# A change to a kernel

A Trainium2 kernel in Tile for eight cores. Each change is traced through the code before it is run; then its result is given, and at the end why.

## The inputs

From the reference program:

~~~python
kernel_name = 'mk_seq_postln_d1_jaxref_r4_0bc02e'
~~~

The reference program's inputs, by name, type and shape, before any split over the cores:

~~~text
L0_attn_x: bfloat16 [2, 2048, 256]
L0_attn_Wq: bfloat16 [1024, 256]
L0_attn_Wk: bfloat16 [1024, 256]
L0_attn_Wv: bfloat16 [1024, 256]
L0_attn_Wo: bfloat16 [256, 1024]
L0_attn_Wg: bfloat16 [16, 256]
L0_attn_Wb: bfloat16 [16, 256]
L0_attn_cq_w: bfloat16 [1024, 1, 4]
L0_attn_cq_b: bfloat16 [1024]
L0_attn_ck_w: bfloat16 [1024, 1, 4]
L0_attn_ck_b: bfloat16 [1024]
L0_attn_cv_w: bfloat16 [1024, 1, 4]
L0_attn_cv_b: bfloat16 [1024]
L0_ffn_gate_w: bfloat16 [64, 256]
L0_ffn_gate_b: bfloat16 [64]
L0_ffn_w1: bfloat16 [64, 176, 256]
L0_ffn_w2: bfloat16 [64, 256, 176]
L0_ffn_w3: bfloat16 [64, 176, 256]
L0_ffn_ws1: bfloat16 [352, 256]
L0_ffn_ws2: bfloat16 [256, 352]
L0_ffn_ws3: bfloat16 [352, 256]
~~~

## The kernel

This version passes the check below. Parts that the changes do not touch are left out, as marked.

~~~python
from concourse import mybir
import concourse.bass as bass
import concourse.tile as tile
F16, F32, BF = mybir.dt.float16, mybir.dt.float32, mybir.dt.bfloat16
I32, U32, I16, U16 = mybir.dt.int32, mybir.dt.uint32, mybir.dt.int16, mybir.dt.uint16
AF = mybir.ActivationFunctionType
ALU = mybir.AluOpType
AX = mybir.AxisListType
DBG = None
GROUPS = [list(range(8))]
NW, NCW = 4, 4
NEG = -60000.0
def input_shard_spec():
    g4 = ("core_b", "hbm")
    g8 = ("core_a", "core_b", "hbm")
    return {
        "L0_attn_Wq": (g4, None), "L0_attn_Wk": (g4, None), "L0_attn_Wv": (g4, None),
        "L0_attn_Wg": (g4, None), "L0_attn_Wb": (g4, None),
        "L0_attn_cq_w": (g4, None, None), "L0_attn_ck_w": (g4, None, None), "L0_attn_cv_w": (g4, None, None),
        "L0_attn_cq_b": (g4,), "L0_attn_ck_b": (g4,), "L0_attn_cv_b": (g4,),
        "L0_ffn_w1": (g8, None, None), "L0_ffn_w2": (g8, None, None), "L0_ffn_w3": (g8, None, None),
    }
def bc(ap, axis, n):
    u = ap.unsqueeze(axis)
    shape = list(u.shape)
    shape[axis] = n
    return u.to_broadcast(shape)
def eo(ap, s, which):
    nd = len(ap.shape)
    if nd == 2:
        return ap.rearrange("p (j two s) -> p j two s", two=2, s=s)[:, :, which, :]
    return ap.rearrange("p h (j two s) -> p h j two s", two=2, s=s)[:, :, :, which, :]
def kernel(tc: tile.TileContext, ins: dict, outs: list) -> None:
    from contextlib import ExitStack
    nc = tc.nc
    V, S, G, T, SY = nc.vector, nc.scalar, nc.gpsimd, nc.tensor, nc.sync
    ins = {k: v[tuple(slice(None) for _ in v.shape)] for k, v in ins.items()}
    x = ins["L0_attn_x"]
    pid = nc.partition_id()
    es = ExitStack()
    with es:
        cst = es.enter_context(tc.tile_pool(name="cst", bufs=1))
# ... lines 43 to 46 left out
        psp = esQ.enter_context(tc.tile_pool(name="psp", bufs=3, space=bass.MemoryType.PSUM))
        esP = ExitStack()
        esA.enter_context(esP)
        def ps(shape, dt=F32):
            return psp.tile(shape, dt, name="ps", tag="ps")
        def dump(name, ap_tile, shape, dt):
            if DBG is not None:
                t = nc.dram_tensor("dbg_" + name, shape, dt)
                SY.dma_start(out=t[:], in_=ap_tile)
        ET = mybir.EngineType
        prep = esP.enter_context(tc.tile_pool(name="prep", bufs=1))
        ms = ExitStack()
        ms.enter_context(tc.manual_schedule(engines={ET.PE, ET.Activation, ET.DVE, ET.Pool, ET.SP}))
        xT = cst.tile([128, 2, 16 + 2048], BF, name="xT")
        xloc = x[bass.ds(pid // 4, 1)].rearrange("o t d -> (o t) d")
        cw, WT = {}, {}
        for n in ("k", "v", "q"):
            WT[n] = prep.tile([128, 2, 256], BF, name="WT" + n)
            cw[n] = prep.tile([128, 256, 4], BF, name="cw" + n)
        def load_cw(n):
            S.dma_start(out=cw[n][:].rearrange("p c j -> p (c j)"),
                        in_=ins[f"L0_attn_c{n}_w"].rearrange("c o j -> (o c j)").partition_broadcast(128))
        def load_w(n):
            SY.dma_start_transpose(out=WT[n][:], in_=ins["L0_attn_W" + n][:, :])
        def load_x(i):
            SY.dma_start_transpose(out=xT[:, :, 16 + i * 512:16 + (i + 1) * 512], in_=xloc[i * 512:(i + 1) * 512, :])
        wgb = cst.tile([8, 256], BF, name="wgb")
        kvb = cst.tile([128, 512], BF, name="kvb")
        qb = cst.tile([128, 2], BF, name="qb")
# ... lines 76 to 82 left out
        S.dma_start(out=wgb[0:4, :], in_=ins["L0_attn_Wg"][:, :])
        S.dma_start(out=wgb[4:8, :], in_=ins["L0_attn_Wb"][:, :])
        S.dma_start(out=kvb[0:1, 0:256], in_=ins["L0_attn_ck_b"].unsqueeze(0))
        S.dma_start(out=kvb[0:1, 256:512], in_=ins["L0_attn_cv_b"].unsqueeze(0))
# ... lines 87 to 91 left out
        dif = cst.tile([128, 128], I32, name="dif")
        G.iota(dif[:], pattern=[[1, 128]], base=0, channel_multiplier=-1)
        ones32 = cst.tile([128, 128], F32, name="ones32")
        V.memset(ones32[:], 1.0)
        warm = cst.tile([128, 1], F32, name="warm")
        S.activation(warm[:], ones32[:, 0:1], AF.Exp)
        onesb = cst.tile([128, 128], BF, name="onesb")
        V.memset(onesb[:], 1.0)
        mneg = cst.tile([128, 512], F16, name="mneg")
        V.memset(mneg[:], 0.0)
        for r in range(2):
            for q in range(2):
                m = mneg[:, r * 256 + q * 128:r * 256 + (q + 1) * 128]
                G.affine_select(m, m, pattern=[[1, 128]], compare_op=ALU.is_ge, fill=NEG, base=q - 1, channel_multiplier=-1)
        m0T = cst.tile([128, 128], F16, name="m0T")
        V.memset(m0T[:], 0.0)
        m0v = m0T[:].rearrange("p (j two) -> p j two", two=2)[:, :, 1]
        G.affine_select(m0v, m0v, pattern=[[2, 64]], compare_op=ALU.not_equal, fill=-1.0, base=0, channel_multiplier=-1)
        ident = cst.tile([128, 128], F16, name="ident")
        V.tensor_scalar(ident[:], dif[:], 0.0, None, ALU.is_equal)
        identb = cst.tile([128, 128], BF, name="identb")
        V.tensor_copy(identb[:], ident[:])
        tri = cst.tile([128, 128], F32, name="tri")
        V.tensor_scalar(tri[:], dif[:], 0.0, None, ALU.is_ge)
        E = cst.tile([128, 64], F16, name="E")
        V.tensor_scalar(E[:], dif[:, 0:64], -64.0, None, ALU.is_equal)
        V.tensor_tensor(E[:], E[:], ident[:, 0:64], ALU.add)
        E0 = cst.tile([128, 64], F16, name="E0")
        V.tensor_copy(E0[:], E[:])
        lm = cst.tile([128, 7, 64], F16, name="lm")
        V.memset(lm[:], -1.0)
        Pt = [None] * 7
        for l in range(1, 7):
            Pt[l] = cst.tile([128, 2, 4, 128], F16, name=f"Pt{l}")
            if l < 3:
                V.memset(Pt[l][:], 0.0)
        Wkv = cst.tile([128, 4, 2, 512], F16, name="Wkv")
        Wq = cst.tile([128, 4, 2, 256], F16, name="Wq")
        def cb(n, j):
            return bc(cw[n][:, :, j], 1, 2)
        for j in range(4):
            V.tensor_tensor(Wkv[:, j, :, 0:256], WT["k"][:], cb("k", j), ALU.mult)
        for j in range(4):
            (G if j % 2 else V).tensor_tensor(Wkv[:, j, :, 256:512], WT["v"][:], cb("v", j), ALU.mult)
        wgbT = cst.tile([128, 2, 8], BF, name="wgbT")
        pt = ps([128, 2, 8], BF)
        for k in range(2):
            T.transpose(pt[:, k, :], wgb[:, k * 128:(k + 1) * 128], identb[0:8, 0:8])
        V.tensor_copy(wgbT[:], pt[:])
        pz = ps([128, 16, 8])
        for n in range(16):
            for k in range(2):
                T.matmul(pz[:, n, :], lhsT=xT[:, k, 16 + n * 128:16 + (n + 1) * 128], rhs=wgbT[:, k, :], start=(k == 0), stop=(k == 1))
        z = cst.tile([128, 16, 8], F32, name="z")
        V.tensor_copy(z[:], pz[:])
        az = cst.tile([128, 16, 8], F32, name="az")
# ... lines 148 to 152 left out
        for j in range(4):
            (G if j % 2 else V).tensor_tensor(Wq[:, j, :, :], WT["q"][:], cb("q", j), ALU.mult)
        qb32 = cst.tile([128, 2], F32, name="qb32")
        V.tensor_scalar(qb32[:], qb[:], 0.125, None, ALU.mult)
        V.tensor_tensor(z[:], z[:], az[:], ALU.subtract)
        g = cst.tile([128, 16, 4], F32, name="g")
        V.tensor_scalar(g[:], z[:, :, 0:4], -100.0, None, ALU.max)
        lnb = cst.tile([128, 16, 4], F32, name="lnb")
# ... lines 161 to 166 left out
        bt = cst.tile([128, 64], F32, name="bt")
        S.activation(bt[:], lnb2, AF.Exp)
        Gc = cst.tile([128, 64], F32, name="Gc")
        V.tensor_copy(Gc[:], pG[:, 0, :])
        hl = cst.tile([128, 2, 128], F16, name="hl")
        Gm = cst.tile([128, 64], F32, name="Gm")
        V.tensor_tensor(Gm[:], pG[:, 0, :], g2, ALU.subtract)
        V.tensor_copy(hl[:, 1, 0:64], Gc[:])
        RA = cst.tile([128, 64], F32, name="RA")
# ... lines 176 to 178 left out
        kt = cst.tile([128, 64], F32, name="kt")
        V.tensor_tensor(kt[:], pG[:, 1, :], Gc[:], ALU.subtract)
        V.tensor_tensor(hl[:, 0, 64:128], RA[:], hl[:, 0, 0:64], ALU.subtract)
        RT = cst.tile([128, 256], F16, name="RT")
# ... lines 183 to 186 left out
        bgx = cst.tile([128, 64], F32, name="bgx")
# ... lines 188 to 190 left out
        nGc = cst.tile([128, 64], F32, name="nGc")
        V.tensor_scalar(nGc[:], Gc[:], -1.0, None, ALU.mult)
        for l in range(1, 7):
            s = 1 << l
            J = 64 // s
            m = lm[:, l, :]
            G.affine_select(m, m, pattern=[[-2 * s, J], [0, s]], compare_op=ALU.is_ge, fill=0.0, base=-s, channel_multiplier=1)
            G.affine_select(m, m, pattern=[[2 * s, J], [0, s]], compare_op=ALU.is_ge, fill=0.0, base=2 * s - 1, channel_multiplier=-1)
        NM = 4
        Mblk = [cst.tile([128, 2, 128], F16, name=f"Mblk{i}") for i in range(NM)]
        Sblk = [cst.tile([128, 2, 128], F16, name=f"Sblk{i}") for i in range(NM)]
# ... lines 202 to 207 left out
        xres = cst.tile([128, NW, 256], BF, name="xres")
        for b in range(2):
            src = x[b].rearrange("(w s a) d -> s a w d", w=NW, s=8)[bass.ds(pid, 1)]
            SY.dma_start(out=xres[b * 64:(b + 1) * 64, :, :], in_=src.rearrange("o a w d -> (o a) w d"))
        gwTb = cst.tile([128, 2, 64], BF, name="gwTb")
        SY.dma_start_transpose(out=gwTb[:], in_=ins["L0_ffn_gate_w"][:, :])
        WoT = cst.tile([128, 8, 256], BF, name="WoT")
        SY.dma_start_transpose(out=WoT[:], in_=ins["L0_attn_Wo"][:, :])
        w1T = cst.tile([128, 2, 1408], BF, name="w1T")
        SY.dma_start_transpose(out=w1T[:], in_=ins["L0_ffn_w1"].rearrange("e i d -> (e i) d"))
        w3T = cst.tile([128, 2, 1408], BF, name="w3T")
        SY.dma_start_transpose(out=w3T[:], in_=ins["L0_ffn_w3"].rearrange("e i d -> (e i) d"))
        ws1T = cst.tile([128, 2, 352], BF, name="ws1T")
        SY.dma_start_transpose(out=ws1T[:], in_=ins["L0_ffn_ws1"][:, :])
        ws3T = cst.tile([128, 2, 352], BF, name="ws3T")
        SY.dma_start_transpose(out=ws3T[:], in_=ins["L0_ffn_ws3"][:, :])
        gbb = cst.tile([128, 64], BF, name="gbb")
        SY.dma_start(out=gbb[:], in_=ins["L0_ffn_gate_b"].partition_broadcast(128))
        w2n = cst.tile([128, 8, 2, 176], BF, name="w2n")
        for e in range(8):
            SY.dma_start(out=w2n[:, e], in_=ins["L0_ffn_w2"][e].rearrange("(t p) i -> p t i", p=128))
        ws2n = cst.tile([128, 2, 352], BF, name="ws2n")
        SY.dma_start(out=ws2n[:], in_=ins["L0_ffn_ws2"].rearrange("(t p) i -> p t i", p=128))
        gwT = cst.tile([128, 2, 64], F32, name="gwT")
        gb32 = cst.tile([128, 64], F32, name="gb32")
        iof = cst.tile([128, 128], F32, name="iof")
        ident32 = cst.tile([128, 128], F32, name="ident32")
        w2T = cst.tile([88, 8, 2, 256], BF, name="w2T")
        ws2T = cst.tile([88, 4, 256], BF, name="ws2T")
        iop = cst.tile([128, 1], F32, name="iop")
        tri2 = cst.tile([128, 130], F16, name="tri2")
        BO = cst.tile([128, 128], F16, name="BO")
        BT = cst.tile([128, 128], F16, name="BT")
        iop4 = cst.tile([128, 1], F32, name="iop4")
        RH = cst.tile([128, 2, 2, 130], F16, name="RH")
        rb_i = cst.tile([128, 1], I32, name="rb_i")
        rt = cst.tile([128, 2], I32, name="rt")
        rb0 = cst.tile([128, 1], F32, name="rb0")
# ... lines 246 to 256 left out
            V.tensor_tensor(BT[:], BT[:], BO[:], ALU.mult)
            V.tensor_scalar(iop4[:], iop[:], 4032.0, None, ALU.add)
            G.iota(rb_i[:], pattern=[[1, 1]], base=0, channel_multiplier=1)
            V.tensor_scalar(rt[:, 0:1], rb_i[:], 7, 9, ALU.bitwise_and, ALU.logical_shift_left)
            V.tensor_scalar(rt[:, 1:2], rb_i[:], 24, 4, ALU.bitwise_and, ALU.logical_shift_left)
            V.tensor_tensor(rb0[:], rt[:, 0:1], rt[:, 1:2], ALU.add)
            V.memset(RH[:, :, :, 129:130], 1.0)
            for hf in range(2):
                V.tensor_copy(RH[:, hf, 0, 128:129], rb0[:])
                V.tensor_scalar(RH[:, hf, 1, 128:129], rb0[:], 64.0, None, ALU.add)
            yield
        def moe_consts():
            V.tensor_copy(ident32[:], ident[:])
            V.tensor_copy(gwT[:], gwTb[:])
            V.tensor_copy(gb32[:], gbb[:])
            G.iota(iof[:], pattern=[[1, 128]], base=0, channel_multiplier=0, allow_small_or_imprecise_dtypes=True)
            for e in range(8):
                pw = ps([88, 2, 256], BF)
                for ih in range(2):
                    for t in range(2):
                        T.transpose(pw[:, ih, t * 128:(t + 1) * 128], w2n[:, e, t, ih * 88:(ih + 1) * 88], identb[:])
                S.copy(w2T[:, e], pw[:])
                yield
            pw = ps([88, 4, 256], BF)
            for ih in range(4):
                for t in range(2):
                    T.transpose(pw[:, ih, t * 128:(t + 1) * 128], ws2n[:, t, ih * 88:(ih + 1) * 88], identb[:])
            S.copy(ws2T[:], pw[:])
            yield
            yield from route_consts()
        zero = cst.tile([128, 768], F16, name="zero")
        acc = [nc.dram_tensor(f"acc{i}", [4224, 256], F16) for i in range(2)]
        def clear_acc():
            V.memset(zero[:], 0.0)
            for i in range(2):
                for k in range(11):
                    SY.dma_start(out=acc[i][k * 384:(k + 1) * 384, :].rearrange("(p r) c -> p (r c)", p=128), in_=zero[:])
        x1tab = nc.dram_tensor("x1tab", [8, NW, 128, 256], F16)
        x1h = cst.tile([128, NW, 256], F16, name="x1h")
        x1T = cst.tile([128, NW, 2, 128], F16, name="x1T")
        MW = cst.tile([128, 8, NW, 16], F16, name="MW")
        MR = cst.tile([128, 8, NW, 16], F16, name="MR")
        x1all = cst.tile([128, NW, 256], F32, name="x1all")
        esP.close()
        psk = esQ.enter_context(tc.tile_pool(name="psk", bufs=1, space=bass.MemoryType.PSUM))
        psy = esQ.enter_context(tc.tile_pool(name="psy", bufs=2, space=bass.MemoryType.PSUM))
        wk = esA.enter_context(tc.tile_pool(name="wk", bufs=2, reuse_waits="tile"))
        ck = esA.enter_context(tc.tile_pool(name="ck", bufs=6, reuse_waits="tile"))
        sm = esA.enter_context(tc.tile_pool(name="sm", bufs=2, reuse_waits="tile"))
        def rsqrt(xt, shape, nm, iters=3):
            y = sm.tile(shape, F32, name=nm + "y", tag=nm + "y")
            t = sm.tile(shape, F32, name=nm + "t", tag=nm + "t")
            V.tensor_scalar(t[:].bitcast(I32), xt.bitcast(I32), 1, None, ALU.arith_shift_right)
            V.tensor_scalar(y[:].bitcast(I32), t[:].bitcast(I32), -1.0, float(0x5F3759DF), ALU.mult, ALU.add)
            for _ in range(iters):
                V.scalar_tensor_tensor(t[:], y[:], -0.5, y[:], ALU.mult, ALU.mult)
                V.tensor_tensor(t[:], t[:], xt, ALU.mult)
                V.scalar_tensor_tensor(y[:], t[:], 1.5, y[:], ALU.add, ALU.mult)
            return y
        bg = []
        bgk = []
        def fill(k=1):
            for _ in range(k):
                for q in (bgk, bg):
                    if q:
                        gen = q.pop(0)
                        if next(gen, "done") != "done":
                            q.append(gen)
        def rsqrt_steps(xt, y, t, iters):
            V.tensor_scalar(t[:].bitcast(I32), xt.bitcast(I32), 1, None, ALU.arith_shift_right)
            yield
            V.tensor_scalar(y[:].bitcast(I32), t[:].bitcast(I32), -1.0, float(0x5F3759DF), ALU.mult, ALU.add)
            yield
            for _ in range(iters):
                V.scalar_tensor_tensor(t[:], y[:], -0.5, y[:], ALU.mult, ALU.mult)
                yield
                V.tensor_tensor(t[:], t[:], xt, ALU.mult)
                yield
                V.scalar_tensor_tensor(y[:], t[:], 1.5, y[:], ALU.add, ALU.mult)
                yield
        st_ = {}
        OTw = {}
        def project(n):
            u0 = n * 4
            t = st_[n] = {}
            pk = psk.tile([128, 512], F32, name="pk")
            def mm(j):
                for k in range(2):
                    o = 16 + n * 128 - 3 + j
                    T.matmul(pk[:], lhsT=xT[:, k, o:o + 128], rhs=Wkv[:, j, k, :], start=False, stop=(j == 3 and k == 1))
            T.matmul(pk[:], lhsT=onesb[:], rhs=kvb[:], start=True, stop=False)
            mm(0)
            yield
            mm(1)
            yield
            mm(2)
            mm(3)
            rv = ck.tile([128, 4, 128], F16, name="rv")
            kraw = sm.tile([128, 4, 64], F32, name="kraw")
            sq = sm.tile([128, 4, 64], F32, name="sq")
            n2 = sm.tile([128, 4], F32, name="n2")
            rs = sm.tile([128, 4], F32, name="rs")
            rt_ = sm.tile([128, 4], F32, name="rt_")
            S.activation(sq[:].rearrange("p h d -> p (h d)"), pk[:, 0:256], AF.Square)
            S.copy(kraw[:].rearrange("p h d -> p (h d)"), pk[:, 0:256])
            yield
            V.tensor_reduce(n2[:], sq[:], axis=AX.X, op=ALU.add)
            V.tensor_tensor(rv[:, :, 0:64], pk[:, 256:512].rearrange("p (h d) -> p h d", h=4),
                            bc(bt[:, u0:u0 + 4], 2, 64), ALU.mult)
            def norm():
                V.tensor_scalar(n2[:], n2[:], 1e-24, None, ALU.max)
                yield
                yield from rsqrt_steps(n2[:], rs, rt_, 2)
                t["rs"] = rs
            bgk.append(norm())
            pq = ps([128, 2, 128])
            qT = ck.tile([128, 2, 128], F16, name="qT")
            def mq(r):
                for j in range(4):
                    for k in range(2):
                        o = 16 + n * 128 - 3 + j
                        T.matmul(pq[:, r, :], lhsT=Wq[:, j, k, r * 128:(r + 1) * 128], rhs=xT[:, k, o:o + 128],
                                 start=(j == 0 and k == 0), stop=(j == 3 and k == 1))
            mq(0)
            yield
            mq(1)
            for r in range(2):
                S.activation(qT[:, r, :], pq[:, r, :], AF.Identity, bias=qb32[:, r:r + 1], scale=0.125)
            Er = sm.tile([128, 4, 64], F16, name="Er")
            G.tensor_copy(Er[:], bc(E[:, u0:u0 + 4], 2, 64))
            t.update(rv=rv, kraw=kraw, qT=qT, Er=Er)
            yield
        def scores(n):
            u0 = n * 4
            t = st_[n]
            qT, Er, rv = t["qT"], t["Er"], t["rv"]
            kh = ck.tile([128, 4, 64], F16, name="kh", bufs=3)
            ktl = ck.tile([128, 4, 64], F16, name="ktl")
            while "rs" not in t:
                fill()
            V.tensor_tensor(kh[:], t["kraw"][:], bc(t["rs"][:], 2, 64), ALU.mult)
            fill()
            G.tensor_tensor(rv[:, :, 64:128], kh[:], bc(bgx[:, u0:u0 + 4], 2, 64), ALU.mult)
            G.tensor_tensor(ktl[:], kh[:], bc(kt[:, u0:u0 + 4], 2, 64), ALU.mult)
            t["ktl"] = ktl
            eg = sm.tile([128, 2, 128], F16, name="eg")
# ... lines 403 to 410 left out
            KTc = ck.tile([128, 2, 128], F16, name="KTc", bufs=3)
            S.copy(KTc[:], pT[:])
            ab = ck.tile([128, 4, 256], F16, name="ab")
            Ds, pkqs = [], []
            def args(par):
                pa = ps([128, 2, 256])
                D = sm.tile([128, 2, 256], F32, name="D")
                T.matmul(pa[:].rearrange("p r t -> p (r t)"), lhsT=ident[:], rhs=mneg[:], start=True, stop=False)
                for r in range(2):
                    u = u0 + 2 * r + par
                    T.matmul(pa[:, r, :], lhsT=E[:, u:u + 1].to_broadcast([128, 128]), rhs=RT[:], start=False, stop=(r == 1))
                for r in range(2):
                    u = u0 + 2 * r + par
                    S.activation(D[:, r, :], pa[:, r, :], AF.Exp, bias=nGc[:, u:u + 1])
                return D
            def prods(par, D):
                pkq = ps([128, 2, 256])
                hs = slice(par * 64, par * 64 + 64)
                for r in range(2):
                    T.matmul(pkq[:, r, 0:128], lhsT=KTc[hs, r, :], rhs=KTc[hs, r, :], start=True, stop=True)
                    T.matmul(pkq[:, r, 128:256], lhsT=KTc[hs, r, :], rhs=qT[hs, r, :], start=True, stop=True)
                V.tensor_tensor(ab[:, par * 2:par * 2 + 2, :], D[:], pkq[:], ALU.mult)
                fill()
            D0 = args(0)
            yield
            prods(0, D0)
            D1 = args(1)
            yield
            prods(1, D1)
            yield
            y0 = sm.tile([128, 4, 128], F16, name="y0")
            yc = ck.tile([128, 4, 128], F16, name="yc", bufs=4)
            xc = ck.tile([128, 4, 128], F16, name="xc", bufs=3)
            G.tensor_tensor(y0[:], ab[:, :, 0:128], bc(m0T[:], 1, 4), ALU.mult)
            G.tensor_tensor(yc[:], y0[:], bc(ident[:], 1, 4), ALU.add)
            qd = ck.tile([128, 2, 128], F16, name="qd")
            G.tensor_tensor(qd[:], qT[:], eg[:], ALU.mult)
            dg = ck.tile([128, 2, 64], F16, name="dg")
            G.tensor_tensor(dg[:], bc(E0[:], 1, 2), eg[:, :, 127:128].to_broadcast([128, 2, 64]), ALU.mult)
            yield
            t.update(ab=ab, qd=qd, dg=dg, Y=yc, X=xc)
            yield
        def invert(n):
            t = st_[n]
            ab, yc, xc = t["ab"], t["Y"], t["X"]
            V.transpose(xc[:].rearrange("p h t -> p (h t)"), yc[:].rearrange("p h t -> p (h t)"))
            fill()
            yield
            for l in range(1, 7):
                s = 1 << l
                pX = psy.tile([128, 4, 64], F32, name="pX")
                for h in range(4):
                    T.matmul(pX[:, h, :], lhsT=ab[:, h, 0:128], rhs=eo(xc[:, h, :], s, 0), start=True, stop=True)
                P = Pt[l][:, n % 2]
                V.tensor_tensor(eo(P, s, 0), pX[:].rearrange("p h (j s) -> p h j s", s=s),
                                bc(lm[:, l, :], 1, 4).rearrange("p h (j s) -> p h j s", s=s), ALU.mult)
                fill()
                yield
                if l < 6:
                    for h in range(4):
                        T.matmul(pX[:, h, :], lhsT=yc[:, h, :], rhs=eo(P[:, h, :], s, 0), start=True, stop=True)
                    if l < 5:
                        V.tensor_tensor(eo(xc[:], s, 0), pX[:].rearrange("p h (j s) -> p h j s", s=s), eo(xc[:], s, 0), ALU.add)
                        fill()
                pY = psy.tile([128, 4, 64], F32, name="pY")
                if l < 5:
                    T.matmul(pY[:].rearrange("p h (j s) -> p h j s", s=s), lhsT=ident[:], rhs=eo(yc[:], s, 1), start=True, stop=False)
                for h in range(4):
                    T.matmul(pY[:, h, :], lhsT=P[:, h, :], rhs=eo(yc[:, h, :], s, 1), start=(l >= 5), stop=(l >= 5 or h == 3))
                if l < 5:
                    S.copy(eo(yc[:], s, 1), pY[:].rearrange("p h (j s) -> p h j s", s=s))
                else:
                    for q in range(64 // s):
                        ev, od = slice(2 * q * s, (2 * q + 1) * s), slice((2 * q + 1) * s, (2 * q + 2) * s)
                        if l == 5:
                            S.copy(xc[od, :, ev], pX[od, :, q * s:(q + 1) * s])
                        S.copy(yc[ev, :, od], pY[ev, :, q * s:(q + 1) * s])
                yield
        def back(n):
            w, c = n // NCW, n % NCW
            t = st_[n]
            ab, Y, rv, ktl = t["ab"], t["Y"], t["rv"], t["ktl"]
            if c == 0:
                OTw[w] = wk.tile([128, 2, 512], F16, name="OT")
            OT = OTw[w]
            pU = ps([128, 4, 128])
            for r in range(2):
                for par in range(2):
                    T.matmul(pU[:, 2 * r + par, :], lhsT=Y[:, par * 2 + r, :], rhs=rv[:, 2 * r + par, :], start=True, stop=True)
            UW = ck.tile([128, 4, 128], F16, name="UW", bufs=3)
            S.copy(UW[:], pU[:])
            yield
            yield
            pM = ps([128, 2, 256])
            for r in range(2):
                for par in range(2):
                    h = 2 * r + par
                    hs = slice(par * 64, par * 64 + 64)
                    T.matmul(pM[hs, r, 0:64], lhsT=UW[:, h, 64:128], rhs=ktl[:, h, :], start=True, stop=True)
                    T.matmul(pM[hs, r, 64:128], lhsT=ktl[:, h, :], rhs=UW[:, h, 0:64], start=True, stop=True)
                    T.matmul(pM[hs, r, 128:256], lhsT=UW[:, h, 64:128], rhs=ab[:, par * 2 + r, 128:256], start=True, stop=True)
            Mb = Mblk[n % NM]
            Sc = ck.tile([128, 2, 64], F16, name="Sc", bufs=4)
            if n > 0:
                for par in range(2):
                    hs = slice(par * 64, par * 64 + 64)
                    V.tensor_tensor(Mb[hs, :, hs], pM[hs, :, 0:64], t["dg"][hs], ALU.add)
                Qh = ck.tile([128, 2, 128], F16, name="Qh", bufs=3)
                V.tensor_tensor(Qh[:], pM[:, :, 128:256], t["qd"][:], ALU.add)
                fill()
                Nn = ck.tile([128, 2, 64], F32, name="Nn", bufs=3)
                S.copy(Nn[:], pM[:, :, 64:128])
                yield
                yield
            if n > 0:
                pS = ps([128, 2, 64])
                for r in range(2):
                    T.matmul(pS[:, r, :], lhsT=Mb[:, r, :], rhs=st_["S"][:, r, :], start=True, stop=True)
                V.tensor_tensor(Sc[:], pS[:], Nn[:], ALU.add)
                fill()
            else:
                S.copy(Sc[:], pM[:, :, 64:128])
            st_["S"] = Sc
            pO = ps([128, 2, 128])
            for r in range(2):
                if n > 0:
                    T.matmul(pO[:, r, :], lhsT=Sblk[(n - 1) % NM][:, r, :], rhs=Qh[:, r, :], start=True, stop=False)
                for par in range(2):
                    h = 2 * r + par
                    hs = slice(par * 64, par * 64 + 64)
                    T.matmul(pO[hs, r, :], lhsT=UW[:, h, 0:64], rhs=ab[:, par * 2 + r, 128:256], start=(n == 0), stop=True)
            S.copy(OT[:, :, c * 128:(c + 1) * 128], pO[:])
            Sb = Sblk[n % NM]
            for par in range(2):
                hs = slice(par * 64, par * 64 + 64)
                G.tensor_copy(Sb[hs, :, hs], Sc[hs, :, :])
            yield
        def tail(w):
            OT = OTw[w]
            OR = wk.tile([128, 8, 2, 64], F16, name="OR")
            with tc.collective(replica_groups=GROUPS, shared_outs=[OR[:]], sems=1) as cc:
                (recv,) = cc.sems
                inc = cc.remote_dma_broadcast_einops(OR[:], OT[:], remote_sem=recv, rearrange="R p c (S a) -> S p R c a")
                cc.wait_inc(recv, inc, acquire=[OR[:]])
            for _ in range(8):
                yield
            py = ps([128, 256])
            ORv = OR[:].rearrange("p (b g) c a -> p b g c a", b=2)
            for b in range(2):
                for k in range(8):
                    T.matmul(py[b * 64:(b + 1) * 64, :], lhsT=ORv[:, b, k // 2, k % 2, :], rhs=WoT[:, k, :], start=(k == 0), stop=(k == 7))
                yield
            y = sm.tile([128, 256], F32, name="y")
            st = sm.tile([128, 6], F32, name="st")
            mv = sm.tile([128, 2], F32, name="mv")
            ve = sm.tile([128, 1], F32, name="ve")
            ry = sm.tile([128, 1], F32, name="ry")
            rt_ = sm.tile([128, 1], F32, name="rt1")
            flag = {}
            def norm():
                V.tensor_tensor(y[:], py[:], xres[:, w, :], ALU.add)
                yield
                V.bn_stats(st[:], y[:])
                yield
                V.bn_aggr(mv[:], st[:])
                yield
                V.tensor_scalar(ve[:], mv[:, 1:2], 1e-5, None, ALU.add)
                yield
                yield from rsqrt_steps(ve[:], ry, rt_, 3)
                V.tensor_scalar(x1all[:, w, :], y[:], mv[:, 0:1], ry[:], ALU.subtract, ALU.mult)
                flag["x1"] = True
            bg.append(norm())
            while "x1" not in flag:
                yield
            xw = x1all[:, w, :]
            S.copy(x1h[:, w, :], xw)
            if w == 2:
                gather_x1(0, 3)
            if w == 3:
                esR = ExitStack()
                rc = esR.enter_context(tc.collective(replica_groups=GROUPS, shared_outs=[x1tab[:, 3:4], MR[:]], sems=2))
                inc = rc.remote_dma_broadcast_einops(x1tab[:, 3:4], x1h[:, 3:4, :], remote_sem=rc.sems[0], repeat="R p w c -> S R w p c")
                rc.wait_inc(rc.sems[0], inc, acquire=[x1tab[:, 3:4]])
            yield
            pt = ps([128, 2, 128])
            for k in range(2):
                T.transpose(pt[:, k, :], x1all[:, w, k * 128:(k + 1) * 128], ident32[:])
            xt32 = sm.tile([128, 2, 128], F32, name="xt32")
            V.tensor_copy(xt32[:], pt[:])
            S.copy(x1T[:, w], pt[:])
            yield
            pl = ps([128, 64])
            for k in range(2):
                T.matmul(pl[:], lhsT=xt32[:, k, :], rhs=gwT[:, k, :], start=(k == 0), stop=(k == 1))
            yield
            mx = sm.tile([128, 1], F32, name="mx")
            V.tensor_reduce(mx[:], pl[:], axis=AX.X, op=ALU.max, negate=True)
            sc = sm.tile([128, 64], F32, name="sc")
            ssum = sm.tile([128, 1], F32, name="ssum")
            S.activation(sc[:], pl[:], AF.Exp, bias=mx[:], accum_out=ssum[:])
            yield
            rsum = sm.tile([128, 1], F32, name="rsum")
            sel = sm.tile([128, 64], F32, name="sel")
            m8 = sm.tile([128, 8], F32, name="m8")
            i8 = sm.tile([128, 8], U32, name="i8")
            i8f = sm.tile([128, 8], F32, name="i8f")
            eq = sm.tile([128, 64, 6], F32, name="eq")
            mk = sm.tile([128, 64], F32, name="mk")
            def pick():
# ... lines 620 to 638 left out
                flag["mw"] = True
            bg.append(pick())
            while "mw" not in flag:
                yield
            if w == 3:
                inc = rc.remote_dma_broadcast_einops(MR[:].rearrange("p r w f -> p r (w f)"), MW[:].rearrange("p r w f -> p r (w f)"),
                                                     remote_sem=rc.sems[1], rearrange="R p S f -> S p R f")
                rc.wait_inc(rc.sems[1], inc, acquire=[MR[:]])
                esR.close()
        def gather_x1(w0, w1):
            with tc.collective(replica_groups=GROUPS, shared_outs=[x1tab[:, w0:w1]], sems=1) as cc:
                (recv,) = cc.sems
                inc = cc.remote_dma_broadcast_einops(x1tab[:, w0:w1], x1h[:, w0:w1, :], remote_sem=recv, repeat="R p w c -> S R w p c")
                cc.wait_inc(recv, inc, acquire=[x1tab[:, w0:w1]])
        def step(gen):
            if gen is not None:
                return next(gen, "done") != "done"
        clear_acc()
        TK = 6
        consts = moe_consts()
        tails, invs, run_tail = [], {}, None
        with tc.manual_schedule(engines={ET.PE, ET.Activation, ET.DVE, ET.Pool}):
            active = []
            for p in range(-3, 17 + 4):
                f1 = project(p + 3) if p + 3 < 16 else None
                f2 = scores(p + 2) if 0 <= p + 2 < 16 else None
                bk = back(p - 1) if 0 <= p - 1 < 16 else None
                if 0 <= p + 1 < 16:
                    active.append(invert(p + 1))
                for tk in range(TK):
                    for k, gen in enumerate(list(active)):
                        if not step(gen):
                            active.remove(gen)
                        if k == 0:
                            step(f1)
                            if tk:
                                step(bk)
                    if not active:
                        step(f1)
                        if tk:
                            step(bk)
                    step(f2)
                    if p >= 12 or p < 0:
                        fill(3)
                    if p >= 1:
                        step(consts)
                    if run_tail is not None and not step(run_tail):
                        run_tail = None
                    if run_tail is None and tails:
                        run_tail = tails.pop(0)
                if 0 <= p - 1 < 16 and (p - 1) % NCW == NCW - 1:
                    tails.append(tail((p - 1) // NCW))
            while step(run_tail) or tails:
                fill(20)
                if tails:
                    run_tail = tails.pop(0)
        dump("x1", x1all[:], [128, NW, 256], F32)
        esA.close()
        esQ.close()
        psp = es.enter_context(tc.tile_pool(name="psp2", bufs=8, space=bass.MemoryType.PSUM))
        wk = es.enter_context(tc.tile_pool(name="wk2", bufs=2, reuse_waits="tile"))
        ck = es.enter_context(tc.tile_pool(name="ck2", bufs=8, reuse_waits="tile"))
        sm = es.enter_context(tc.tile_pool(name="sm2", bufs=2, reuse_waits="tile"))
        PR = wk.tile([128, 2, 8, NW, 256], F16, name="PR", bufs=1)
        FO = [wk.tile([128, 8, 2, 256], BF, name="FO") for _ in range(2)]
        esC = ExitStack()
        fin = esC.enter_context(tc.collective(replica_groups=GROUPS, shared_outs=[PR[:], FO[0][:], FO[1][:]], sems=6))
        ME = cst.tile([128, 2, 8, 32], F16, name="ME")
        for q in range(2):
            (S.copy if q else V.tensor_copy)(ME[:, q].rearrange("p e (w r) -> p e w r", w=NW), MR[:, :, :, q * 8:q * 8 + 8].rearrange("p r w e -> p e w r"))
        OH = cst.tile([128, 2, 2, 128], F16, name="OH")
        OH2 = cst.tile([128, 2, 2, 128], F16, name="OH2")
# ... lines 711 to 714 left out
        tot = sm.tile([128, 2, 2], F16, name="tot")
# ... lines 716 to 723 left out
        off = sm.tile([128, 2, 2], F32, name="off")
        V.tensor_copy(off[:], po[:])
        end = sm.tile([128, 2, 2], F32, name="end")
        V.tensor_tensor(end[:], off[:], tot[:], ALU.add)
        for hf in range(2):
            X = G if hf else V
            for b in range(2):
                X.tensor_scalar(OH[:, hf, b, :], iof[:], off[:, hf, b:b + 1], None, ALU.is_ge)
                if hf:
                    X.tensor_scalar(OH2[:, hf, b, :], iof[:], end[:, hf, b:b + 1], None, ALU.is_lt)
                    X.tensor_tensor(OH[:, hf, b, :], OH[:, hf, b, :], OH2[:, hf, b, :], ALU.mult)
                else:
                    X.scalar_tensor_tensor(OH[:, hf, b, :], iof[:], end[:, hf, b:b + 1], OH[:, hf, b, :], ALU.is_lt, ALU.mult)
        V.tensor_tensor(RH[:, :, :, 0:64], pc[:, :, 0:128].rearrange("p f (b a) -> p f b a", b=2), bc(off[:], 3, 64), ALU.add)
        cmp = cst.tile([128, 4, 2, 64], F32, name="cmp")
        wrb = cst.tile([128, 4, 2, 66], F32, name="wrb")
# ... lines 740 to 749 left out
        aloc = cst.tile([128, 8], F32, name="aloc")
        V.tensor_reduce(aloc[:], cmp[:].rearrange("p q f a -> p (q f) a"), axis=AX.X, op=ALU.add)
        idf = cst.tile([128, 8], F32, name="idf")
        V.tensor_tensor(idf[:], aloc[:], rb_, ALU.add)
        idu = cst.tile([128, 8], U32, name="idu")
        V.tensor_copy(idu[:], idf[:])
        inv = cst.tile([128, 8], F32, name="inv")
        V.tensor_scalar(inv[:], oc_, -1.0, 1.0, ALU.mult, ALU.add)
        V.scalar_tensor_tensor(inv[:], inv[:], iop4[:], idf[:], ALU.mult, ALU.add)
        ids = cst.tile([128, 8], U32, name="ids")
# ... lines 760 to 763 left out
        wt = cst.tile([128, 8], F32, name="wt")
        V.tensor_reduce(wt[:], c2, axis=AX.X, op=ALU.add)
        aS = cst.tile([88, NW, 4, 128], F16, name="aS")
        for w in range(NW):
# ... lines 768 to 774 left out
            t1 = sm.tile([88, 4, 128], F32, name="t1")
            S.activation(t1[:], p1[:], AF.Silu)
            V.tensor_tensor(aS[:, w], t1[:], p3[:], ALU.mult)
        zs = cst.tile([128, NW, 256], F32, name="zs")
# ... lines 779 to 785 left out
        def gather(s_):
            xg[s_] = ck.tile([128, 256], F16, name="xg")
            G.indirect_dma_start(out=xg[s_][:], out_offset=None, in_=xflat,
                                 in_offset=bass.IndirectOffsetOnAxis(ap=idu[:, s_:s_ + 1], axis=0))
        def flip(s_):
            pT = ps([128, 2, 128], F16)
            for k in range(2):
                T.transpose(pT[:, k, :], xg[s_][:, k * 128:(k + 1) * 128], ident[:])
            xgT[s_] = ck.tile([128, 2, 128], F16, name="xgT")
            V.tensor_copy(xgT[s_][:], pT[:])
        def hidden(s_):
            e = (s_ % 2) * 4 + s_ // 2
            ph = ps([88, 4, 128])
            for m, wT in ((0, w1T), (1, w3T)):
                for ih in range(2):
                    for k in range(2):
                        T.matmul(ph[:, m * 2 + ih, :], lhsT=wT[:, k, e * 176 + ih * 88:e * 176 + (ih + 1) * 88], rhs=xgT[s_][:, k, :], start=(k == 0), stop=(k == 1))
            t1 = ck.tile([88, 2, 128], F32, name="te")
            S.activation(t1[:], ph[:, 0:2, :], AF.Silu)
            ae[s_] = ck.tile([88, 2, 128], F16, name="ae")
            V.tensor_tensor(ae[s_][:], t1[:], ph[:, 2:4, :], ALU.mult)
        def down(s_):
            e = (s_ % 2) * 4 + s_ // 2
            py = ps([128, 256])
            for ih in range(2):
                T.matmul(py[:], lhsT=ae[s_][:, ih, :], rhs=w2T[:, e, ih, :], start=(ih == 0), stop=(ih == 1))
            yb[s_] = ck.tile([128, 256], F16, name="yb")
            S.mul(yb[s_][:], py[:], wt[:, s_:s_ + 1])
        def scatter(s_):
            G.indirect_dma_start(out=acc[s_ % 2][:, :], out_offset=bass.IndirectOffsetOnAxis(ap=ids[:, s_:s_ + 1], axis=0),
                                 in_=yb[s_][:], in_offset=None, compute_op=ALU.add)
        with tc.manual_schedule(engines={ET.PE, ET.Activation, ET.DVE, ET.Pool}):
# ... lines 818 to 827 left out
        for h in range(2):
            for i in range(2):
                src = acc[i][0:4096, :].rearrange("(s w p) c -> s w p c", s=8, w=NW)[:, 2 * h:2 * h + 2]
                dst = PR[:, i, :, 2 * h:2 * h + 2, :]
                inc = fin.remote_dma_broadcast_einops(dst, src, remote_sem=fin.sems[2 * h + i], rearrange="R S w p c -> S p R w c")
                fin.wait_inc(fin.sems[2 * h + i], inc, acquire=[dst])
        with tc.manual_schedule(engines={ET.PE, ET.Activation, ET.DVE}):
            pfs = [ps([128, 512]) for _ in range(2)]
            for h in range(2):
                for i in range(2):
                    for r in range(8):
                        T.matmul(pfs[h][:], lhsT=ident[:], rhs=PR[:, i, r, 2 * h:2 * h + 2, :].rearrange("p w c -> p (w c)"),
                                 start=(i == 0 and r == 0), stop=(i == 1 and r == 7))
            chains, fos = [], []
            def ln(h):
                y = sm.tile([128, 2, 256], F32, name="y")
                mv = sm.tile([128, 2, 2], F32, name="mv")
                ve = sm.tile([128, 2], F32, name="ve")
                ry = sm.tile([128, 2], F32, name="ry")
                rt_ = sm.tile([128, 2], F32, name="rt2")
                fo = wk.tile([128, 2, 256], BF, name="fo")
                V.tensor_tensor(y[:], pfs[h][:].rearrange("p (w c) -> p w c", w=2), zs[:, 2 * h:2 * h + 2, :], ALU.add)
                yield
                sts = [sm.tile([128, 6], F32, name=f"st{k}") for k in range(2)]
# ... lines 852 to 858 left out
                yield
                yield from rsqrt_steps(ve[:], ry, rt_, 3)
                for k in range(2):
                    V.tensor_scalar(fo[:, k, :], y[:, k, :], mv[:, k, 0:1], ry[:, k:k + 1], ALU.subtract, ALU.mult)
                    yield
                inc = fin.remote_dma_broadcast_einops(FO[h][:], fo[:], remote_sem=fin.sems[4 + h], repeat="R p w c -> S p R w c")
                fin.wait_inc(fin.sems[4 + h], inc, acquire=[FO[h][:]])
            g0, g1 = ln(0), ln(1)
            for _ in range(17):
                step(g0)
            live = [g0, g1]
            while live:
                live = [x_ for x_ in live if step(x_)]
        esC.close()
        for h in range(2):
            for k in range(2):
                w = 2 * h + k
                for b in range(2):
                    (SY if b else S).dma_start(out=outs[0][b, w * 512:(w + 1) * 512, :].rearrange("(r a) d -> a r d", r=8), in_=FO[h][b * 64:(b + 1) * 64, :, k, :])
~~~

## The check

Each version is built for the chip and then run in the instruction-level simulator with its race detector on. The run must end, and the outputs must be finite and agree with the reference within bounds. A version can fail by a data race, a semaphore race, a deadlock, NaN or inf, wrong values, a read of memory that it has not written, or a refusal by the build. The simulator fills memory that was never written with NaN and refuses most reads of bytes that still belong to an earlier tile. Tile gives a tile its slot at its first write; tiles of one tag take their slots in the order in which the code first writes them, while other ready work may be reordered; a deadlock over slots is found when the kernel is built.

## Change 1, to the kernel above

~~~diff
--- before.py
+++ after.py
@@ -11,7 +11,7 @@
 NW, NCW = 4, 4
 NEG = -60000.0
 def input_shard_spec():
-    g4 = ("core_b", "hbm")
+    g4 = ("core_a", "core_b")
     g8 = ("core_a", "core_b", "hbm")
     return {
         "L0_attn_Wq": (g4, None), "L0_attn_Wk": (g4, None), "L0_attn_Wv": (g4, None),
@@ -58,7 +58,7 @@
         ms = ExitStack()
         ms.enter_context(tc.manual_schedule(engines={ET.PE, ET.Activation, ET.DVE, ET.Pool, ET.SP}))
         xT = cst.tile([128, 2, 16 + 2048], BF, name="xT")
-        xloc = x[bass.ds(pid // 4, 1)].rearrange("o t d -> (o t) d")
+        xloc = x[bass.ds(pid % 2, 1)].rearrange("o t d -> (o t) d")
         cw, WT = {}, {}
         for n in ("k", "v", "q"):
             WT[n] = prep.tile([128, 2, 256], BF, name="WT" + n)
@@ -265,11 +265,13 @@
                 V.tensor_copy(RH[:, hf, 0, 128:129], rb0[:])
                 V.tensor_scalar(RH[:, hf, 1, 128:129], rb0[:], 64.0, None, ALU.add)
             yield
-        def moe_consts():
+        def gate_consts():
             V.tensor_copy(ident32[:], ident[:])
             V.tensor_copy(gwT[:], gwTb[:])
             V.tensor_copy(gb32[:], gbb[:])
             G.iota(iof[:], pattern=[[1, 128]], base=0, channel_multiplier=0, allow_small_or_imprecise_dtypes=True)
+            yield
+        def moe_consts():
             for e in range(8):
                 pw = ps([88, 2, 256], BF)
                 for ih in range(2):
@@ -303,6 +305,8 @@
         wk = esA.enter_context(tc.tile_pool(name="wk", bufs=2, reuse_waits="tile"))
         ck = esA.enter_context(tc.tile_pool(name="ck", bufs=6, reuse_waits="tile"))
         sm = esA.enter_context(tc.tile_pool(name="sm", bufs=2, reuse_waits="tile"))
+        def py_(shape):
+            return psy.tile(shape, F32, name="pY", tag="pY")
         def rsqrt(xt, shape, nm, iters=3):
             y = sm.tile(shape, F32, name=nm + "y", tag=nm + "y")
             t = sm.tile(shape, F32, name=nm + "t", tag=nm + "t")
@@ -370,7 +374,7 @@
                 t["rs"] = rs
             bgk.append(norm())
             pq = ps([128, 2, 128])
-            qT = ck.tile([128, 2, 128], F16, name="qT")
+            qT = ck.tile([128, 2, 128], F16, name="qT", bufs=4)
             def mq(r):
                 for j in range(4):
                     for k in range(2):
@@ -440,7 +444,7 @@
             yield
             y0 = sm.tile([128, 4, 128], F16, name="y0")
             yc = ck.tile([128, 4, 128], F16, name="yc", bufs=4)
-            xc = ck.tile([128, 4, 128], F16, name="xc", bufs=3)
+            xc = ck.tile([128, 4, 128], F16, name="xc", bufs=4)
             G.tensor_tensor(y0[:], ab[:, :, 0:128], bc(m0T[:], 1, 4), ALU.mult)
             G.tensor_tensor(yc[:], y0[:], bc(ident[:], 1, 4), ALU.add)
             qd = ck.tile([128, 2, 128], F16, name="qd")
@@ -523,7 +527,7 @@
                 yield
                 yield
             if n > 0:
-                pS = ps([128, 2, 64])
+                pS = py_([128, 2, 64])
                 for r in range(2):
                     T.matmul(pS[:, r, :], lhsT=Mb[:, r, :], rhs=st_["S"][:, r, :], start=True, stop=True)
                 V.tensor_tensor(Sc[:], pS[:], Nn[:], ALU.add)
@@ -547,19 +551,21 @@
             yield
         def tail(w):
             OT = OTw[w]
-            OR = wk.tile([128, 8, 2, 64], F16, name="OR")
+            OR = wk.tile([128, 2, 8, 64], F16, name="OR")
             with tc.collective(replica_groups=GROUPS, shared_outs=[OR[:]], sems=1) as cc:
                 (recv,) = cc.sems
-                inc = cc.remote_dma_broadcast_einops(OR[:], OT[:], remote_sem=recv, rearrange="R p c (S a) -> S p R c a")
+                inc = 0
+                for c in range(2):
+                    inc += cc.remote_dma_broadcast_einops(OR[:, c], OT[:, c], remote_sem=recv, rearrange="R p (S a) -> S p R a")
                 cc.wait_inc(recv, inc, acquire=[OR[:]])
-            for _ in range(8):
-                yield
-            py = ps([128, 256])
-            ORv = OR[:].rearrange("p (b g) c a -> p b g c a", b=2)
-            for b in range(2):
-                for k in range(8):
-                    T.matmul(py[b * 64:(b + 1) * 64, :], lhsT=ORv[:, b, k // 2, k % 2, :], rhs=WoT[:, k, :], start=(k == 0), stop=(k == 7))
-                yield
+            if w == 3:
+                yield from consts
+            for _ in range(5 if w < 3 else 0):
+                yield
+            py = py_([128, 256])
+            for k in range(8):
+                T.matmul(py[:], lhsT=OR[:, k % 2, k - k % 2:k - k % 2 + 2, :].rearrange("p b a -> p (b a)"), rhs=WoT[:, k, :], start=(k == 0), stop=(k == 7))
+            yield
             y = sm.tile([128, 256], F32, name="y")
             st = sm.tile([128, 6], F32, name="st")
             mv = sm.tile([128, 2], F32, name="mv")
@@ -584,22 +590,22 @@
                 yield
             xw = x1all[:, w, :]
             S.copy(x1h[:, w, :], xw)
-            if w == 2:
-                gather_x1(0, 3)
+            if w < 3:
+                gather_x1(w, w + 1)
             if w == 3:
                 esR = ExitStack()
                 rc = esR.enter_context(tc.collective(replica_groups=GROUPS, shared_outs=[x1tab[:, 3:4], MR[:]], sems=2))
                 inc = rc.remote_dma_broadcast_einops(x1tab[:, 3:4], x1h[:, 3:4, :], remote_sem=rc.sems[0], repeat="R p w c -> S R w p c")
                 rc.wait_inc(rc.sems[0], inc, acquire=[x1tab[:, 3:4]])
             yield
-            pt = ps([128, 2, 128])
+            pt = py_([128, 2, 128])
             for k in range(2):
                 T.transpose(pt[:, k, :], x1all[:, w, k * 128:(k + 1) * 128], ident32[:])
             xt32 = sm.tile([128, 2, 128], F32, name="xt32")
             V.tensor_copy(xt32[:], pt[:])
             S.copy(x1T[:, w], pt[:])
             yield
-            pl = ps([128, 64])
+            pl = py_([128, 64])
             for k in range(2):
                 T.matmul(pl[:], lhsT=xt32[:, k, :], rhs=gwT[:, k, :], start=(k == 0), stop=(k == 1))
             yield
@@ -654,43 +660,54 @@
             if gen is not None:
                 return next(gen, "done") != "done"
         clear_acc()
-        TK = 6
+        GAPS = [5] * 15
         consts = moe_consts()
-        tails, invs, run_tail = [], {}, None
+        tails, run_tail = [], None
+        START = [sum(GAPS[:n]) for n in range(16)]
+        LAST = START[15] + 32
         with tc.manual_schedule(engines={ET.PE, ET.Activation, ET.DVE, ET.Pool}):
-            active = []
-            for p in range(-3, 17 + 4):
-                f1 = project(p + 3) if p + 3 < 16 else None
-                f2 = scores(p + 2) if 0 <= p + 2 < 16 else None
-                bk = back(p - 1) if 0 <= p - 1 < 16 else None
-                if 0 <= p + 1 < 16:
-                    active.append(invert(p + 1))
-                for tk in range(TK):
-                    for k, gen in enumerate(list(active)):
-                        if not step(gen):
-                            active.remove(gen)
-                        if k == 0:
-                            step(f1)
-                            if tk:
-                                step(bk)
-                    if not active:
-                        step(f1)
-                        if tk:
-                            step(bk)
-                    step(f2)
-                    if p >= 12 or p < 0:
-                        fill(3)
-                    if p >= 1:
-                        step(consts)
-                    if run_tail is not None and not step(run_tail):
-                        run_tail = None
-                    if run_tail is None and tails:
-                        run_tail = tails.pop(0)
-                if 0 <= p - 1 < 16 and (p - 1) % NCW == NCW - 1:
-                    tails.append(tail((p - 1) // NCW))
-            while step(run_tail) or tails:
+            invs, others, sco = [], [], []
+            for tick in range(LAST):
+                for n in range(16):
+                    d = tick - START[n]
+                    if d == 0:
+                        others.append((project(n), n, 0))
+                    if d == 6:
+                        sco.append(scores(n))
+                    if d == 12:
+                        invs.append((invert(n), n))
+                    if d == 25:
+                        others.append((back(n), n, 1))
+                def rest():
+                    for it in list(others):
+                        if not step(it[0]):
+                            others.remove(it)
+                            if it[2] and it[1] % NCW == NCW - 1:
+                                tails.append(tail(it[1] // NCW))
+                for k, it in enumerate(sorted(invs, key=lambda i: i[1])):
+                    if not step(it[0]):
+                        invs.remove(it)
+                    if k == 0:
+                        rest()
+                if not invs:
+                    rest()
+                for gen in list(sco):
+                    if not step(gen):
+                        sco.remove(gen)
+                fill(3)
+                if tick == 22:
+                    step(gate_consts())
+                if run_tail is not None and not step(run_tail):
+                    run_tail = None
+                if run_tail is None and tails:
+                    run_tail = tails.pop(0)
+            while others:
+                rest()
+            while run_tail is not None or tails:
                 fill(20)
-                if tails:
+                if run_tail is not None and not step(run_tail):
+                    run_tail = None
+                if run_tail is None and tails:
                     run_tail = tails.pop(0)
         dump("x1", x1all[:], [128, NW, 256], F32)
         esA.close()
~~~

### Trace

1. The diff, hunk by hunk.
 - `g4` becomes `("core_a", "core_b")`: the attention weights' shard axes.
 - `xloc` takes `pid % 2`: the batch that each core projects.
 - `gate_consts` is split out of `moe_consts`: `ident32`, `gwT`, `gb32`, `iof`.
 - `py_` allocates from `psy` under tag `pY` (2 bufs, shared with `invert`).
 - `qT` goes to bufs 4 (from 6), `xc` to bufs 4 (from 3).
 - `pS`, `py`, `pt`, `pl` move from tag `ps` to tag `pY`.
 - `OR` becomes `[128, 2, 8, 64]`, filled by two broadcasts on one semaphore; `py` becomes one group over 128 partitions; `consts` is drained in `tail(3)`.
 - `gather_x1(w, w + 1)` runs for each of w = 0, 1, 2.
 - The outer loop becomes a tick schedule with gap 5.

2. Shards. Previously batch = `pid // 4`, and the receiver read `"p (b g) c a -> p b g c a", b=2`, so sender R = 4b + g with g given by (core_b, hbm). That fixes pid = 4·core_a + 2·core_b + hbm. Now g = 2·core_a + core_b = pid // 2 and b = hbm = pid % 2, so R = 2g + b. Core 5 holds head group 2 of batch 1: `pid % 2` = 1 agrees. `L0_ffn_w1`, `L0_ffn_w2` and `L0_ffn_w3` keep `g8`, and `xres` still uses the whole `pid`. `%` stands where `//` stood in the same kind of register expression, with values 0 and 1 inside x.

3. Does the Wo product pair the right rows? `lhsT=OR[:, k % 2, k - k % 2:k - k % 2 + 2, :]`: k = 0 gives c = 0, R = 0..1, so g = 0, b = 0, 1. k = 5 gives c = 1, R = 4..5, so g = 2. k = 7 gives c = 1, R = 6..7, g = 3. The old code used `ORv[:, b, k // 2, k % 2, :]` with the same `WoT[:, k, :]`; g = k // 2 and c = k % 2 in both. The two 64-runs are adjacent in OR, so the merged column is b·64 + a, which is the row order of `xres[b * 64:...]`. One group, start at k = 0, covers all four quadrants, matching the Trainium skill's PSUM rule that the first matmul clears the bits on the quadrants it writes.

4. The exchange. `"R p (S a) -> S p R a"` on `OT[:, c]` (128 × 512 = 8·64) fills `OR[:, c]` (128, 8, 64). Both halves increment `recv`. Could the wait pass early? `inc += ...` sums both and `cc.wait_inc(recv, inc, acquire=[OR[:]])` asks for the total. The DMA page warns about a partial count being filled by a later DMA; only the full sum is awaited here, so neither half can stand in for the other.

5. Ticks for one block n, d = tick − 5n. `project` runs d = 0..5: pk d 0–3, pq written at d 3, read at d 4, `t.update` by d 4. `scores` starts at d 6 and has six steps before `invert` at d 12; the old schedule also gave it exactly six (TK = 6) before `invert` read `t["ab"]`, which bounds the lines partly left out. `invert` has one transpose step and twelve more: d 12..24, last writing yc at d 24. `back` starts at d 25. For n > 0: pU at 25, pM at 27, pS and pO at 29, exhausted at 30. For n = 15 this is 75 + 30 = 105, below LAST = 107. State order: back(n−1) sets `st_["S"]` in an earlier tick than back(n) reads it.

6. SBUF rings, first write to last read.
 - qT: d 4 to about d 10; the fourth successor writes at d 24. Four slots hold.
 - yc: d 9 or 10 to d 25; n+4 writes at 29 or later. Holds.
 - xc: d 12 to d 23; n+4 at 32. Holds.
 - ab: d 8 to d 29 with six slots, reuse at d 38. rv: d 3 to 25, reuse at 33. ktl: d 6 to 27, reuse at 36.
 - kraw (bufs 2): d 2 to d 6, reuse at d 12. eg: about 6 to 10, reuse at 16.
 - Space: qT loses 2 × 512 bytes, xc gains 1024; OR is unchanged. Net zero.

7. PSUM banks: psp 3, psk 1, psy two tags × 2 = 8. `py_` names tag `pY`, the tag of `invert`'s `pY`, so no ninth bank appears. Every new tile is at most 1 KiB per partition.

8. Can tag `pY` deadlock with two slots? `invert` writes pY and its `S.copy` reads follow in the same step. pS is written and added in the same step, pt likewise. Two tiles outlive a step. `py` is written at the end of tick t; `bg.append(norm())` comes at t+1 and `V.tensor_tensor(y[:], py[:], ...)` at a fill of t+2. `pl` is written at t and read at the next tail step. Only one `run_tail` is live, so py and pl never coexist.
 Tick t+1 in the middle: active inverts at d 14, 19, 24 make two pY tiles, plus perhaps pS. Each is read out before the next is written, so all use the slot that py leaves. Slots come from a free pool, so at most two are live in issue order, and every release is written before the allocation that needs it. That order itself is an execution without a cycle.

9. pX under gap 5. At d 13, 18, 23: the oldest writes pX for l = 6 and `V` reads it in the step; the middle one finishes its pX from d 17 before the youngest takes a slot. `sorted(invs)` fixes this order, so two slots suffice. psk: pk(n) is last read at d 3 and pk(n+1) starts at d 5. Among `ps` tiles only pq survives a tick, with three slots.

10. Constants. `step(gate_consts())` at tick 22 executes all four statements before its yield. The first tail is appended at tick 15 + 30 = 45, so `ident32` and `gwT` precede their first reads. `moe_consts` products (`w2T`, `ws2T`, the route constants) are drained by `yield from consts` in `tail(3)`, before the expert phase. The lines of `pick` are partly left out; no printed line shows it reading a route constant.

11. Tails and OT. tail(0) sends from about tick 46. OT for w = 2 shares its slot and is first written by back(8) at 40 + 29 = 69. w = 3 starts at 89, while tail(1) is appended at 65. `fill(3)` plus the inner fills drain norm and pick in a few ticks, so the tail queue does not fall behind. Final loop: `run_tail` and `tails` are both tested and bg is filled by 20.

12. x1 gathers. w = 0, 1, 2 each copy `x1h[:, w, :]` and then send that same slice to disjoint `x1tab[:, w:w+1]`; w = 3 keeps `rc`. Together they cover 0..3 as before. All cores trace the same collective order, each send before its wait.

13. Weighing. Nothing printed breaks a value, a slot or a wait. The riskiest new access is `py` held in a two-slot tag shared with `invert`; it is closed by pY's same-step `S.copy` reads and by the single live tail. The remaining doubt is the summed semaphore count and the unseen `pick`. The forecast is a pass.

Verdict before the run: it passes the check (chance of passing: 82 in 100).

### Result

The version passed the check.

## Why change 1 passed

A near version deadlocked:

~~~text
concourse.bass_interp.DeadlockException: Deadlock detected!
Tile pX_977 (needed by I-978, InstMatmult from kernel.py::463) is waiting for a slot of tag 'pX' (without tag= or offset=, a tile's tag is its name) of pool 'psy' (bufs=2); all of that tag's slots are held by pX_961, pX_970.
If the tiles on a line above must be live at the same time, raise bufs= for their tag or give some of them another tag.
Core 0, ins I-979, InstMatmult from kernel.py::463 deadlocked waiting for instruction I-978, InstMatmult from kernel.py::463 to start in instruction I-979
[cut]
~~~

From that version to this one (the hunks that bear on the fault; 13 others are left out):

~~~diff
--- before.py
+++ after.py
@@ -655,8 +661,8 @@
                 return next(gen, "done") != "done"
         clear_acc()
-        GAP = 4
+        GAPS = [5] * 15
         consts = moe_consts()
         tails, run_tail = [], None
-        START = [GAP * n for n in range(16)]
+        START = [sum(GAPS[:n]) for n in range(16)]
         LAST = START[15] + 32
         with tc.manual_schedule(engines={ET.PE, ET.Activation, ET.DVE, ET.Pool}):
~~~

The tightest place is the two-slot tag `pX` in `psy`. An `invert` starts at d 12 and allocates `pX` for level l at d 11 + 2l. For l below 6 it still uses that tile at the next tick, for the second matmuls and for either the add into `xc` or, at l = 5, the `S.copy`. At l = 6 the tile is finished in the same step.

`GAPS = [5] * 15` puts neighbouring blocks on opposite parity. At d 13, 18, 23 the middle block holds one tile, the oldest takes and finishes the second, the middle one releases, and the youngest allocates. At d 16, 21 and d 14, 19 two are held, and at d 12, 17, 22 and d 15, 20 no more than two. The count never reaches three.

The near version had `GAP = 4`, so all live blocks share a parity. At d 13, 17, 21 (first at tick 21, blocks 2, 1, 0) levels 1, 3 and 5 each allocate a tile that must survive the tick. The message shows exactly this: `pX_977` waits while `pX_961` and `pX_970` hold both slots. The tick is likely, since the message names only tiles. The rule, that a slot is freed only after its tile's last use, comes from the message and the code. The old `TK = 6` spacing had at most two inverts at odd steps together.

On a chip. No chip run of this version is shown, and a pass in the simulator leaves that open.

The trace in hindsight. No conclusion fails, but step 5 has the ticks of `back(15)` wrong. At tick 100 `invert(15)` runs out and leaves `invs` empty, so `rest()` runs at `k == 0` and again under `if not invs`. `back(15)` therefore takes two steps in that tick and is exhausted at tick 104, not 105, which is still below LAST. Step 9 decided it: it traced d 13, 18, 23 and found two `pX` slots enough, which is the count that breaks at gap 4. It tried only that combination, though d 16, 21 and d 14, 19 also use both slots; they fit. Step 13 ranked `py` as the riskiest access, while the near version failed on `pX`. The pass settles the doubts left in step 13, for the simulator: the summed count on `recv` and the unseen lines of `pick`. Steps 5 and 10 rested partly on left-out lines of `scores`, `pick` and `route_consts`.

To carry over. When a change alters the spacing of overlapping pipeline blocks, list for every tick residue which blocks hold a tile across the tick or take one within it, and compare the most held at once with the tag's bufs; here an even spacing of 4 aligned three holders on two slots, where 5 did not.
